# A change to a kernel

A Trainium2 kernel in raw Bass. Each change is traced through the code before it is run; then its result is given, and at the end why.

## The inputs

From the reference program:

~~~python
kernel_name = 'mk_adj_resnorm_d2_adj_r2_647bff'
_drawn_inputs = setup_inputs
def setup_inputs(seed: int=0):
    np.random.seed(seed)
    _w = jnp.asarray
    def _rec_inputs():
        import jax
        import jax.numpy as jnp
        _gk = jax.random.key(seed)
        x = -0.0002928 + 1 * jax.random.normal(jax.random.fold_in(_gk, 1), (2048, 512), jnp.float32)
        _w = (1.0 + jnp.arange(2048, dtype=jnp.float32)) ** (-0.5)
        _w = _w / _w.mean()
        _pij = jnp.clip(0.0078125 * _w[:, None] * _w[None, :], 0.0, 1.0)
        _a = jax.random.uniform(jax.random.fold_in(_gk, 2), (2048, 2048)) < _pij
        _af = _a.astype(jnp.float32)
        adj = _af
        return (x, adj)
    x, adj = _rec_inputs()
    def _L0_gnn_setup():
        import jax, jax.numpy as jnp
        import numpy as np
        N = 2048
        D_IN = 512
        H = 16
        DH = D_IN // H
        ALPHA = 0.2
        MASK_VAL = -65500.0
        key = jax.random.key(seed)
        ks = jax.random.split(key, 7)
        x = jax.random.normal(ks[0], (N, D_IN), dtype=jnp.float32)
        adj = jax.random.randint(ks[1], (N, N), 0, 2).astype(jnp.float32)
        s = 1.0 / np.sqrt(D_IN)
        W_seq = jax.random.normal(ks[2], (D_IN, D_IN), dtype=jnp.float32) * s
        a1 = jax.random.normal(ks[3], (DH,), dtype=jnp.float32) / np.sqrt(DH)
        a2 = jax.random.normal(ks[4], (DH,), dtype=jnp.float32) / np.sqrt(DH)
        W_out = jax.random.normal(ks[5], (D_IN, D_IN), dtype=jnp.float32) * s
        b_out = jax.random.normal(ks[6], (D_IN,), dtype=jnp.float32) * 0.01
        return {'x': x, 'adj': adj, 'W_seq': W_seq, 'a1': a1, 'a2': a2, 'W_out': W_out, 'b_out': b_out}
    _L0_gnn_all = _L0_gnn_setup()
    _L0_gnn_in = {k: v for k, v in _L0_gnn_all.items() if k in ('W_seq', 'a1', 'a2', 'W_out', 'b_out')}
    del _L0_gnn_all
    def _L1_gnn_setup():
        import jax, jax.numpy as jnp
        import numpy as np
        N = 4096
        D = 512
        def adjacent_mat(adj):
            adj = adj + jnp.eye(adj.shape[0], dtype=adj.dtype)
            deg = jnp.sum(adj, axis=1)
            dinv = jnp.where(deg > 0, deg ** (-0.5), 0.0).astype(adj.dtype)
            return dinv[:, None] * adj * dinv[None, :]
        key = jax.random.key(seed)
        k1, k2 = jax.random.split(key)
        x = jax.random.normal(k1, (N, D), dtype=jnp.float32)
        Coefficient2 = 1e-08 * jnp.ones((N, N), dtype=jnp.float32)
        A = jax.random.uniform(k2, (N, N), dtype=jnp.float32)
        return {'x': x, 'Coefficient2': Coefficient2, 'A': A}
    _L1_gnn_all = _L1_gnn_setup()
    _L1_gnn_in = {k: v for k, v in _L1_gnn_all.items() if k in ()}
    del _L1_gnn_all
    return {'x': x, 'adj': adj, 'L0_gnn_W_seq': _L0_gnn_in['W_seq'], 'L0_gnn_a1': _L0_gnn_in['a1'], 'L0_gnn_a2': _L0_gnn_in['a2'], 'L0_gnn_W_out': _L0_gnn_in['W_out'], 'L0_gnn_b_out': _L0_gnn_in['b_out']}
def setup_inputs(seed=0):
    import zlib
    import numpy as np
    out = dict(_drawn_inputs(seed))
    spreads = {}
    factors = {}
    for name, (base, spread) in spreads.items():
        noise = np.random.default_rng([zlib.crc32(name.encode()), seed]).standard_normal(out[name].shape)
        drawn = base * np.exp(spread * noise) if base else spread * noise
        out[name] = jnp.asarray(drawn.astype(out[name].dtype))
    for name, factor in factors.items():
        out[name] = (out[name] * factor).astype(out[name].dtype)
    return out
~~~

## The kernel

This version passes the check below. Parts that the changes do not touch are left out, as marked.

~~~python
import numpy as np
# ... lines 2 to 8 stand in the diff
    N, D = x.shape
    NT = N // P
    H = 16
    DH = D // H
    DV = DH + 1
    KC = D // P
    SLOPE = 0.2
    EPS = 1e-5
    BIG = 2.0 ** 60
    SPLIT = 2.0 ** 11
    UNSPLIT = 1.0 / SPLIT
    TOP = 2.0 ** 14
# ... lines 21 to 34 stand in the diff
        def sb(name, shape, dt):
            return ctx.enter_context(nc.sbuf_tensor(name, shape, dt))
        def sem(name):
            return ctx.enter_context(nc.semaphore(name))
        MT = sb("MT", [P, NT, N], bf16)
        SEQ = sb("SEQ", [P, NT, H, DV], f32)
        X1 = SEQ[:, :, :, :].rearrange("p t h d -> p t (h d)")
        RG = sb("RG", [P, 8192], f32)
        adj_f = RG[:, 0:2 * N].rearrange("p (u n) -> p u n", u=2)
        G = RG[:, :].bitcast(bf16).rearrange("p (s n) -> p s n", s=NG)
# ... lines 45 to 51 stand in the diff
        WS = RZ[:, 4096:6144].rearrange("p (k d) -> p k d", k=KC)
        xs = RZ[:, 6144:7168].rearrange("p (u d) -> p u d", u=2)
        xT = RZ[:, 7168:8192].rearrange("p (u d) -> p u d", u=2)
        WO = RZ[:, 4096:6144].rearrange("p (k d) -> p k d", k=KC)
        wk = RZ[:, 0:4096].rearrange("p (b u d) -> p b u d", b=4, u=2)
        hT, xr, vv, ee = wk[:, 0], wk[:, 1], wk[:, 2], wk[:, 3]
        wk2 = RZ[:, 6144:8192].rearrange("p (b u d) -> p b u d", b=2, u=2)
        rr, v2x = wk2[:, 0], wk2[:, 1]
        PNB = 2 * NT * 6 * DV
        RP = sb("RP", [P, 3 * NT * P], f32)
        assert PNB // 2 + NT * 5 * DV <= 3 * NT * P
        PN = RP[:, 0:PNB // 2].bitcast(f16).rearrange("p (u t c d) -> p u t c d", u=2, t=NT, c=6)
        o = PNB // 2
        T = RP[:, o:o + NT * 2 * DV].rearrange("p (t e d) -> p t e d", t=NT, e=2)
        o += NT * 2 * DV
        V2 = RP[:, o:o + NT * 2 * DV].rearrange("p (t e d) -> p t e d", t=NT, e=2)
        o += NT * 2 * DV
# ... lines 69 to 74 stand in the diff
        HC = W5[:, 2:4, :]
        s1T = W5[0:H, :, :].rearrange("p k d -> p (k d)")
        lw, yw = W5[:, 0:2, :], W5[:, 2:4, :]
        idf = sb("idf", [P, P], f32)
        idb = sb("idb", [P, P], bf16)
        id2 = sb("id2", [P, P], bf16)
        mone = sb("mone", [P, 1], f32)
        ones = sb("ones", [P, NT], bf16)
# ... lines 83 to 93 stand in the diff
        EMP = sb("EMP", [P, NT], f32)
        DINV = sb("DINV", [P, NT], f32)
        DSX = sb("DSX", [P, NT], f32)
        DSZ = sb("DSZ", [P, NT], f32)
        DSL = sb("DSL", [P, NT], f32)
        NEr = sb("NEr", [NT, P], bf16)
        RD = sb("RD", [P, NT], f32)
        AV = sb("AV", [P, 2, DH], f32)
        WA = sb("WA", [P, KC, 2 * H], f32)
        bst = sb("bst", [P, 2, 6], f32)
        mv = sb("mv", [P, 2, 2], f32)
        vps = sb("vps", [P, 2], f32)
        rstd = sb("rstd", [P, 2], f32)
        mhalf = sb("mhalf", [P, NT], f32)
        RMAX = bass.bass_isa.ReduceOp.max
        pb = [ctx.enter_context(nc.psum_tensor(f"bank{i}", [P, 512], f32)) for i in range(8)]
        consts = sem("consts")
        wseq_in = sem("wseq_in")
        a_in = sem("a_in")
        x_in = [sem(f"x_in{u}") for u in range(2)]
        adj_in = [sem(f"adj_in{u}") for u in range(2)]
        xT_ps = sem("xT_ps")
        xT_sb = sem("xT_sb")
# ... lines 117 to 119 left out
        seq_sb = sem("seq_sb")
        s_sb = sem("s_sb")
        adjb_done = sem("adjb_done")
        mask_done = sem("mask_done")
        col_ps = sem("col_ps")
        mtA_ps = sem("mtA_ps")
        mtB_ps = sem("mtB_ps")
        mtA_sb = sem("mtA_sb")
        mtB_sb = sem("mtB_sb")
# ... lines 129 to 135 stand in the diff
        s1T_sb = sem("s1T_sb")
        s1_stored = sem("s1_stored")
        texp_in = sem("texp_in")
        texp_out = sem("texp_out")
        tabs_done = sem("tabs_done")
# ... lines 141 to 148 left out
        pn_ready = sem("pn_ready")
        z_ready = sem("z_ready")
        g_ready = sem("g_ready")
        g_used = sem("g_used")
        lo_out = sem("lo_out")
        bank_free = sem("bank_free")
# ... lines 155 to 157 left out
        deg_done = sem("deg_done")
# ... lines 159 to 190 left out
        class Steps:
            def __init__(self, s):
                self.s, self.n, self.made = s, 0, 0
            def mark(self, ins):
                ins.then_inc(self.s, 1)
                self.n = self.n + 1
                self.made = self.made + 1
            def wait(self, eng):
                eng.wait_ge(self.s, self.n)
            def enter(self, i, start, per):
                self.base, self.start, self.per, self.made = self.n, start, per, 0
                self.n = i * per + (self.base - start * per)
            def leave(self, end):
                assert self.made == self.per
                self.n = self.base + (end - self.start) * self.per
        block = ctx.enter_context(nc.Block())
        DS = bass.ds
        def sums(b, n):
# ... lines 209 to 231 stand in the diff
            sp.dma_start(nonempty_row.rearrange("(t p) -> t p", p=P), NEr[:, :]).then_inc(ne_stored, 16)
            sp.wait_ge(s1_stored, 16)
# ... lines 234 to 249 stand in the diff
            sp.dma_start(BB, b_out.rearrange("(o d) -> o d", o=1).broadcast_to([P, D])).then_inc(bb_in, 16)
            def load_xr(t, u):
                sp.dma_start(xr[:, u, :], x[DS(t * P, P), :]).then_inc(xr_in[u], 16)
            def load_ap(t, u):
                sp.dma_start(APN[:, u, :, :],
                             adj.rearrange("(t p) i -> p t i", p=P)[:, :, DS(t * P, P)]).then_inc(ap_in[u], 16)
            sp.wait_ge(g_ready, H * NT)
            for u in range(2):
                load_xr(u, u)
            sp.wait_ge(g_used, H * NT + NG)
            sp.wait_ge(hid_done, H)
            for u in range(2):
                load_ap(u, u)
            with sp.Fori(1, NT // 2) as p:
                for u in range(2):
                    t = p * 2 + u
                    sp.wait_ge(var_done, t - 1)
                    load_xr(t, u)
            with sp.Fori(1, NT // 2) as p:
                for u in range(2):
                    t = p * 2 + u
                    sp.wait_ge(s2_done, t - 1)
                    load_ap(t, u)
            with sp.Fori(0, NT // 2) as p:
                for u in range(2):
                    t = p * 2 + u
                    sp.wait_ge(out_ready, t + 1)
                    sp.dma_start(out[DS(t * P, P), :], yw[:, u, :]).then_inc(out_st[u], 16)
            for u in range(2):
                sp.wait_ge(out_st[u], 16 * (NT // 2))
        @block.gpsimd
        def _(gp):
            own = Steps(pool)
            own.mark(gp.memset(idf[:, :], 0.0))
            own.mark(gp.memset(idb[:, :], 0.0))
            own.mark(gp.memset(id2[:, :], 0.0))
            own.mark(gp.memset(mone[:, :], -1.0))
# ... lines 287 to 299 stand in the diff
                if not first:
                    gp.wait_ge(g_used, h * NT + (NG - NT))
# ... lines 302 to 307 stand in the diff
                    gp.tensor_tensor(V2[:, :, e, :], seq_h, w, ALU.mult).then_inc(v2_ready, 1)
            def combine(h, first=False):
                gp.wait_ge(bank_free, h * NB + 2 * NB)
                for e, tab in enumerate((AA, BBT)):
                    w = tab[:, DS(h, 1), :].rearrange("p o t -> p (o t)").unsqueeze(2).broadcast_to([P, NT, DV])
                    own.mark(gp.tensor_tensor(T[:, :, e, :], T[:, :, e, :], w, ALU.mult))
                own.wait(gp)
                if not first:
                    gp.wait_ge(hid_done, h)
                gp.tensor_tensor(ND[:, :, :], T[:, :, 0, :], T[:, :, 1, :], ALU.add).then_inc(comb_ready, 1)
# ... lines 318 to 320 left out
            gp.wait_ge(deg_done, 1)
            gp.tensor_tensor(DINV[:, :], DINV[:, :], mhalf[:, :], ALU.pow).then_inc(pow_done, 1)
# ... lines 323 to 335 left out
            def rstd_of(t, u, ready, done):
                gp.wait_ge(ready, t + 1)
                gp.tensor_tensor(rstd[:, u:u + 1], vps[:, u:u + 1], mhalf[:, 0:1], ALU.pow).then_inc(done, 1)
            def x_minus_1(t, u):
                gp.wait_ge(xr_in[u], (t - u) * 8 + 16)
                gp.tensor_tensor(xr[:, u, :], xr[:, u, :], mone[:, :].broadcast_to([P, D]), ALU.add).then_inc(xm_done, 1)
# ... lines 342 to 346 left out
            own.wait(gp)
            own.mark(gp.tensor_tensor(S2P[:, 0, :, :], APN[:, 0, :, :], MT[:, :, 0:P], ALU.add))
            own.wait(gp)
            gp.tensor_tensor(S2P[:, 0, 0, :], S2P[:, 0, 0, :], id2[:, :], ALU.add).then_inc(s2_done, 1)
            rstd_of(0, 0, var_done, rstd_done)
            rstd_of(1, 1, var_done, rstd_done)
            with gp.Fori(1, NT // 2) as p:
                for u in range(2):
                    x_minus_1(p * 2 + u, u)
                    rstd_of(p * 2 + u, u, var_done, rstd_done)
            with gp.Fori(0, NT // 2) as p:
                for u in range(2):
                    rstd_of(p * 2 + u, u, var2_done, rstd2_done)
# ... lines 360 to 366 stand in the diff
                    last = tr(pb[u][:, k * P:(k + 1) * P], xs[:, u, k * P:(k + 1) * P], idf[:, :])
                last.then_inc(xT_ps, 1)
            def seq_product(t, u, bank_used=True, bank4_used=True, wa=False):
                pe.wait_ge(xT_sb, t + 1)
# ... lines 371 to 377 stand in the diff
                if bank4_used:
                    pe.wait_ge(s_sb, t)
                for k in range(KC):
                    last = mm(pb[4][:, 0:2 * H], xT[:, u, k * P:(k + 1) * P], WA[:, k, :], start=(k == 0), stop=(k == KC - 1))
                last.then_inc(s_ps, 1)
            def mask_tiles(t, u, banks_used=True):
                pe.wait_ge(adjb_done, t + 1)
                for j in range(NT):
                    last = mm(pb[7][:, j:j + 1], adj_b[:, u, j * P:(j + 1) * P], ones[:, 0:1], start=False, stop=True,
                              skip_group_check=True)
                last.then_inc(col_ps, 1)
                pe.wait_ge(mask_done, t + 1)
# ... lines 390 to 395 stand in the diff
                        last = tr(bk[:, jj * P:(jj + 1) * P], mask_b[:, u, j * P:(j + 1) * P], idb[:, :])
                    last.then_inc(ps, 1)
# ... lines 398 to 403 stand in the diff
            seq_product(1, 1, False)
            x_transpose(2, 0)
            mask_tiles(1, 1)
            with pe.Fori(1, NT // 2 - 1) as p:
                for u in range(2):
# ... lines 409 to 418 left out
            pe.wait_ge(seq_sb, NT)
            for t in range(NT):
                last = tr(pb[t // 4][0:H, (t % 4) * P:(t % 4 + 1) * P], S1[:, :, t], idf[:, :])
                if t % 4 == 3:
                    last.then_inc(s1T_ps, 1)
            tr(pb[4][0:NT, 0:P], EMP[:, :], idf[:, :]).then_inc(ne_ps, 1)
            pe.wait_ge(s1T_sb, KC)
            pe.wait_ge(ne_sb, 1)
# ... lines 427 to 450 stand in the diff
                for k in range(KC):
                    last = tr(pb[u][:, k * P:(k + 1) * P], HC[:, u, k * P:(k + 1) * P], idf[:, :])
                last.then_inc(hT_ps, 1)
            def out_product(t, u, bank_used=True):
                pe.wait_ge(hT_sb, t + 1)
                if bank_used:
                    pe.wait_ge(v_added, t - 1)
                for k in range(KC):
                    last = mm(pb[2 + u][:, :], hT[:, u, k * P:(k + 1) * P], WO[:, k, :], start=(k == 0), stop=(k == KC - 1))
                last.then_inc(o_ps, 1)
# ... lines 461 to 478 left out
            def product(t, u, free, free_at, ready, moving, done, each=None):
# ... lines 480 to 482 left out
                for j in range(NT):
                    if each is not None:
                        pe.wait_ge(each, j + 1)
                    for l in range(2):
                        last = mm(pb[4 + 2 * u + l][:, :], S2P[:, u, j, :], moving[:, l, j, :],
                                  start=(j == 0), stop=(j == NT - 1))
                last.then_inc(done, 1)
# ... lines 490 to 497 left out
            with pe.Fori(1, NT // 2) as p:
# ... lines 499 to 502 left out
        def _(sc):
            A = nc.scalar.activation
            def cast_adj(t, u, fresh=False):
                sc.wait_ge(adj_in[u], (t - u) * 8 + 16)
                if not fresh:
                    sc.wait_ge(col_ps, t - 1)
                    sc.wait_ge(mask_done, t - 1)
# ... lines 510 to 517 stand in the diff
            cast_adj(0, 0, True)
            cast_adj(1, 1, True)
            evacuate(0, 0)
            with sc.Fori(1, NT // 2) as p:
                for u in range(2):
                    cast_adj(p * 2 + u, u)
                    evacuate(p * 2 + (u - 1), 1 - u)
            evacuate(NT - 1, 1)
            for k in range(KC):
                sc.wait_ge(s1T_ps, k + 1)
                A(s1T[:, k * 512:(k + 1) * 512], pb[k][0:H, :], ACT.Copy, scale=-BIG).then_inc(s1T_sb, 1)
            sc.wait_ge(texp_in, 1)
            A(FF, EE, ACT.Exp, scale=SLOPE).then_inc(act, 1)
            A(AA, AA, ACT.Exp, scale=1.0 - SLOPE).then_inc(act, 1)
            A(BBT, BBT, ACT.Exp, scale=SLOPE - 1.0).then_inc(act, 1)
            sc.wait_ge(act, 3)
            A(EE, EE, ACT.Exp).then_inc(texp_out, 1)
            def low_sums(h, first=False):
                sc.wait_ge(g_used, h * NT + (NT + NG))
                if not first:
                    sc.wait_ge(comb_ready, h)
                for b in range(NB):
                    n = min(IB, NT - b * IB)
                    A(T[:, b * IB:b * IB + n, :, :], sums(b, n)[:, :, :, 1, :], ACT.Copy, scale=UNSPLIT).then_inc(lo_out, 1)
# ... lines 542 to 548 stand in the diff
                    if j in ACTZ:
                        n = ACTZ.index(j)
                        if n >= NZ:
                            sc.wait_ge(g_ready, h * NT + (ACTZ[n - NZ] + 1))
# ... lines 553 to 572 stand in the diff
                if not fresh:
                    sc.wait_ge(o_ps, t - 1)
                A(hT[:, u, :], pb[u][:, :], ACT.Copy).then_inc(hT_sb, 1)
            def copy_hid(t, u, fresh=False):
                if not fresh:
                    sc.wait_ge(hT_ps, t - 1)
                A(HC[:, u, :].rearrange("p (h d) -> p h d", d=DH),
                  SEQ[:, DS(t, 1), :, 0:DH].rearrange("p o h d -> p (o h) d"), ACT.Copy).then_inc(hc_done, 1)
            def elu_exp(t, u):
                sc.wait_ge(v_added, t + 1)
                A(ee[:, u, :], vv[:, u, :], ACT.Exp).then_inc(ex_done, 1)
            def high_x(t, u):
                sc.wait_ge(v2x_done, t + 1)
                A(XH[:, 0, DS(t, 1), :].rearrange("p o d -> p (o d)"), v2x[:, u, :], ACT.Copy, scale=UNSPLIT).then_inc(xh_done, 1)
            sc.wait_ge(g_ready, H * NT)
            sc.wait_ge(hid_done, H)
            sc.wait_ge(g_used, H * NT + NG)
            copy_hid(0, 0, True)
            copy_hid(1, 1, True)
            move_hT(0, 0, True)
            copy_hid(2, 0)
            move_hT(1, 1, True)
            def first_layer(t, u, n=None):
                if n is None or n < NT - 1:
# ... lines 597 to 612 stand in the diff
                if not fresh:
                    sc.wait_ge(yv_done, t - 1)
                A(lw[:, u, :], pb[5 + 2 * u][:, :], ACT.Copy, scale=DSL[:, DS(t, 1)]).then_inc(yl_done, 1)
            def high_z(t, u):
                sc.wait_ge(yv_done, t + 1)
                A(ZH[:, 0, DS(t, 1), :].rearrange("p o d -> p (o d)"), yw[:, u, :], ACT.Copy, scale=UNSPLIT).then_inc(zh_done, 1)
            sc.wait_ge(xl_done, NT)
# ... lines 620 to 622 left out
            with sc.Fori(1, NT // 2) as p:
# ... lines 624 to 626 left out
            def low_o(t, u, free, free_at):
                sc.wait_ge(o2_ps, t + 1)
                sc.wait_ge(free, free_at)
                A(lw[:, u, :], pb[5 + 2 * u][:, :], ACT.Copy, scale=UNSPLIT / ZS).then_inc(ol_done, 1)
            for u in range(2):
                low_o(u, u, yv_done, NT)
            with sc.Fori(1, NT // 2) as p:
                for u in range(2):
                    low_o(p * 2 + u, u, ov_done, p * 2 + (u - 1))
        @block.vector
        def _(ve):
            V = nc.vector
# ... lines 639 to 644 stand in the diff
                own.wait(ve)
# ... lines 646 to 655 stand in the diff
                own.mark(V.tensor_scalar(EMP[:, DS(t, 1)], RS[:, u:u + 1], 0.0, None, ALU.is_equal))
                V.tensor_copy(ROW[:, DS(t, 1)], RS[:, u:u + 1]).then_inc(row_done, 1)
                own.wait(ve)
                if not fresh:
                    ve.wait_ge(mtB_ps, t - 1)
                V.tensor_scalar(mask_b[:, u, :], adj_b[:, u, :], EMP[:, DS(t, 1)], None, ALU.max).then_inc(mask_done, 1)
                ve.wait_ge(s_ps, t + 1)
                V.tensor_copy(TAB[:, 0:2, :, DS(t, 1)].rearrange("p e h o -> p e (h o)"),
# ... lines 664 to 673 stand in the diff
            move_xT(0, 0, True)
            prologue_tile(0, 0, fresh=True, more_fresh=True)
            prologue_tile(1, 1, fresh=True)
            with ve.Fori(1, NT // 2 - 1) as p:
                own.enter(p, 1, 2)
                for u in range(2):
                    prologue_tile(p * 2 + u, u)
# ... lines 681 to 690 stand in the diff
            ve.wait_ge(row_done, NT)
            own.mark(V.tensor_tensor(ROW[:, :], pb[7][:, 0:NT], ROW[:, :], ALU.add))
            own.wait(ve)
# ... lines 694 to 702 stand in the diff
            own.mark(V.tensor_scalar(BBT, AA, 0.0, None, ALU.max))
            own.wait(ve)
            own.mark(V.tensor_scalar(AA, AA, 0.0, None, ALU.min))
            own.wait(ve)
            V.tensor_scalar(S2, S2, BIG, None, ALU.mult).then_inc(texp_in, 1)
            own.mark(V.tensor_copy(SEQ[:, :, :, DH], VM[:, :].unsqueeze(1).broadcast_to([P, NT, H])))
            own.mark(V.reciprocal(RV[:, :], VM[:, :]))
            own.wait(ve)
            own.mark(V.tensor_scalar(RV[:, :], RV[:, :], TOP * SPLIT, None, ALU.mult))
            own.wait(ve)
            rvb = RV[:, :].unsqueeze(2).broadcast_to([P, H, NT])
            ve.wait_ge(texp_out, 1)
            own.mark(V.tensor_tensor(EE, EE, rvb, ALU.mult))
            own.mark(V.tensor_tensor(FF, FF, rvb, ALU.mult))
            own.wait(ve)
            V.memset(RD[:, :], 1.0).then_inc(tabs_done, 1)
            def low_operands(h, u):
# ... lines 720 to 722 left out
                own.wait(ve)
                V.tensor_scalar(PN[:, u, :, 2:4, :].rearrange("p t c d -> p t (c d)"),
                                PN[:, u, :, 4:6, :].rearrange("p t c d -> p t (c d)"), -1.0, None, ALU.mult).then_inc(pn_ready, 1)
            def high_sums(h):
                for b in range(NB):
                    n = min(IB, NT - b * IB)
                    ve.wait_ge(lo_out, h * NB + (b + 1))
                    V.tensor_tensor(T[:, b * IB:b * IB + n, :, :], sums(b, n)[:, :, :, 0, :], T[:, b * IB:b * IB + n, :, :],
                                    ALU.add).then_inc(bank_free, 1)
            def hidden_head(h):
                ve.wait_ge(comb_ready, h + 1)
                own.mark(V.reciprocal(RD[:, :], ND[:, :, DH]))
                own.wait(ve)
                V.scalar_tensor_tensor(SEQ[:, :, DS(h, 1), 0:DH].rearrange("p t o d -> p t (o d)"), ND[:, :, 0:DH],
                                       VM[:, DS(h, 1)], RD[:, :].unsqueeze(2).broadcast_to([P, NT, DH]),
                                       ALU.mult, ALU.mult).then_inc(hid_done, 1)
            def att_head(h, u, first=False, last=False):
                ve.wait_ge(s1b_in[u], (h - u) * 8 + 16)
                ve.wait_ge(kb_ready, h + 1)
                for j in range(NT):
                    s = (u * NT + j) % NG
                    ve.wait_ge(g_used, h * NT + (j + 1))
                    if j in ACTZ:
                        n = ACTZ.index(j)
                        ve.wait_ge(z_ready, h * NV + (n + 1))
                        V.tensor_tensor(G[:, s, :], Z[:, (u * NV + n) % NZ, :], MT[:, j, :], ALU.min).then_inc(g_ready, 1)
                    else:
                        V.scalar_tensor_tensor(G[:, s, :], S1B[:, u, :], KB[:, u, j:j + 1], MT[:, j, :],
                                               ALU.is_lt, ALU.mult).then_inc(g_ready, 1)
                    if j == AT_SUMS and not first:
                        high_sums(h - 1)
                    if j == AT_LOW and not last:
                        low_operands(h + 1, 1 - u)
                    if j == AT_HID and not first:
                        hidden_head(h - 1)
# ... lines 758 to 809 left out
            def first_layer(t, u, n=None):
                if n is None or n < NT:
                    add_bias(t, u)
                if n is None or 3 <= n:
                    low_x(t - 3, 1 - u)
                def before():
                    if n is None or 2 <= n < NT + 2:
                        normalise(t - 2, u)
                if n is None or 1 <= n <= NT:
                    elu_and_add(t - 1, 1 - u, before)
                else:
                    before()
# ... lines 822 to 874 left out
            def o_sum(t, u, between, fresh=False):
# ... lines 876 to 879 left out
                own.wait(ve)
                V.tensor_tensor(yw[:, u, :], yw[:, u, :], X1[:, DS(t, 1), 0:D].rearrange("p o d -> p (o d)"), ALU.add).then_inc(ov_done, 1)
                ve.wait_ge(ov_done, t + 1)
                norm_stats(yw[:, u, :], u, var2_done, between)
            def o_norm(t, u):
                ve.wait_ge(rstd2_done, t + 1)
                V.tensor_scalar(yw[:, u, :], yw[:, u, :], mv[:, u, 0:1], rstd[:, u:u + 1], ALU.subtract, ALU.mult).then_inc(out_ready, 1)
# ... lines 887 to 901 left out
def kernel(**inputs):
    import numpy as _np
    import concourse.bacc as _bacc
    from concourse import mybir as _mybir
    from concourse.bass_utils import run_bass_kernel_spmd as _run
    nc = _bacc.Bacc("TRN2", target_bir_lowering=False, num_devices=1)
    arrays, args = {}, []
    for name in _INS:
        a = _np.ascontiguousarray(inputs[name])
        arrays[f"in_{name}_dram"] = a
        args.append(nc.dram_tensor(f"in_{name}_dram", a.shape, _mybir.dt.from_np(a.dtype), kind="ExternalInput").ap())
    for i, (shape, dtype) in enumerate(_OUTS):
        dt = _mybir.dt.from_np(_np.dtype(dtype))
# ... lines 915 to 920 stand in the diff
~~~

## The check

Each version is built for the chip and then run in the instruction-level simulator with its race detector on. The run must end, and the outputs must be finite and agree with the reference within bounds. A version can fail by a data race, a semaphore race, a deadlock, NaN or inf, wrong values, a read of memory that it has not written, or a refusal by the build. The simulator fills memory that was never written with NaN and refuses most reads of bytes that still belong to an earlier tile.

## Change 1, to the kernel above

~~~diff
--- before.py
+++ after.py
@@ -2,7 +2,7 @@
 import concourse.bass as bass
 from concourse import mybir
 from contextlib import ExitStack
-def gat_then_normalised_adjacency(nc, x, adj, w_seq, a1, a2, w_out, b_out, out, s1_rows, nonempty_row):
+def gat_then_normalised_adjacency(nc, x, adj, w_seq, a1, a2, w_out, b_out, out, s1_rows, nonempty_row, xt_tiles):
     f32, bf16, f16 = mybir.dt.float32, mybir.dt.bfloat16, mybir.dt.float16
     ALU, ACT, AX = mybir.AluOpType, mybir.ActivationFunctionType, mybir.AxisListType
     P = 128
@@ -21,14 +21,19 @@
     XS = 2.0 ** 9
     ZS = 2.0 ** 4
     NG = 8
-    NZ = 4
+    NZ = 3
+    HP = 4
+    PAIRS = (H - HP) // 2
+    CP = 2 * DH
+    SEQ_AT = (4, 5, 7, 8, 10, 11, 13, 14)
     DIRECT = (3, 7, 11, 15)
     NV = NT - len(DIRECT)
     IB = 3
     NB = -(-NT // IB)
     HALF = NT // 2
+    assert len(SEQ_AT) == HALF
     ACTZ = [j for j in range(NT) if j not in DIRECT]
-    AT_SUMS, AT_HIGH, AT_LOW, AT_HID = 5, 8, 10, 13
+    AT_SEQ, AT_SUMS, AT_HIGH, AT_LOW, AT_HID = 4, 5, 8, 10, 13
     assert (2 * NV) % NZ == 0 and (2 * NT) % NG == 0
     ctx = ExitStack()
     with ctx:
@@ -45,7 +50,8 @@
         XH = RG[:, :].bitcast(f16).rearrange("p (l t d) -> p l t d", l=2, t=NT)
         RZ = sb("RZ", [P, 8192], f32)
         ZH = RZ[:, :].bitcast(f16).rearrange("p (l t d) -> p l t d", l=2, t=NT)
-        Z = RZ[:, 0:4096].bitcast(bf16).rearrange("p (s n) -> p s n", s=NZ)
+        Z = RZ[:, 0:NZ * N // 2].bitcast(bf16).rearrange("p (s n) -> p s n", s=NZ)
+        XT2 = RZ[:, NZ * N // 2:NZ * N // 2 + 2 * D].rearrange("p (u d) -> p u d", u=2)
         S1B = RZ[:, 4096:8192].rearrange("p (u n) -> p u n", u=2)
         adj_b = RZ[:, 0:2048].bitcast(bf16).rearrange("p (u n) -> p u n", u=2)
         mask_b = RZ[:, 2048:4096].bitcast(bf16).rearrange("p (u n) -> p u n", u=2)
@@ -69,6 +75,9 @@
         ND = RP[:, o:o + NT * DV].rearrange("p (t d) -> p t d", t=NT)
         APN = RP[:, 0:2 * NT * P].rearrange("p (u t i) -> p u t i", u=2, t=NT)
         S2P = RP[:, 2 * NT * P:3 * NT * P].bitcast(bf16).rearrange("p (u t i) -> p u t i", u=2, t=NT)
+        WP = sb("WP", [P, KC, CP], f32)
+        WSQ = RG[:, 4096:4096 + KC * D].rearrange("p (k d) -> p k d", k=KC)
+        XSQ = RG[:, 6144:6144 + D]
         W5 = sb("W5", [P, 4, D], f32)
         WAtmp = W5[:, :, :].rearrange("p k (h d) -> p (k h) d", d=DH)
         BB = W5[:, 0, :]
@@ -83,11 +92,15 @@
         NEB = sb("NEB", [P, N], bf16)
         TAB = sb("TAB", [P, 6, H, NT], f32)
         S1, S2, EE, FF, AA, BBT = (TAB[:, i] for i in range(6))
-        VMT = T[:, :, 0, 0:H]
+        XN = sb("XN", [P, NT], f32)
+        XM = sb("XM", [P, 2], f32)
         VM = sb("VM", [P, H], f32)
-        C2 = sb("C2", [P, H], f32)
+        RMX = sb("RMX", [P, H + 1], f32)
+        C2 = RMX[:, 0:H]
         RV = sb("RV", [P, H], f32)
-        red = sb("red", [P, 2, H], f32)
+        red = sb("red", [P, H + 1], f32)
+        onesf = sb("onesf", [P, P], f32)
+        half = sb("half", [P, H], f32)
         KB = sb("KB", [P, 2, NT], f32)
         RS = sb("RS", [P, 2], f32)
         ROW = sb("ROW", [P, NT], f32)
@@ -129,7 +142,16 @@
         dve = sem("dve_step")
         pool = sem("pool_step")
         act = sem("act_step")
-        vm_done = sem("vm_done")
+        wsq_done = sem("wsq_done")
+        wn_ps = sem("wn_ps")
+        wn_max = sem("wn_max")
+        wn_done = sem("wn_done")
+        xn_done = sem("xn_done")
+        xT_st = [sem(f"xT_st{u}") for u in range(2)]
+        xt2_in = [sem(f"xt2_in{u}") for u in range(2)]
+        wp_in = sem("wp_in")
+        seqp_ps = sem("seqp_ps")
+        seqp_sb = sem("seqp_sb")
         red_done = sem("red_done")
         allred = sem("allred")
         s1T_ps = sem("s1T_ps")
@@ -209,23 +231,31 @@
             return pb[b][:, 0:n * 4 * DV].rearrange("p (i e l d) -> p i e l d", i=n, e=2, l=2)
         @block.sync
         def _(sp):
+            def load_x(t, u):
+                sp.dma_start(xs[:, u, :], x[DS(t * P, P), :]).then_inc(x_in[u], 16)
+            load_x(0, 0)
             sp.dma_start(WS, w_seq.rearrange("(k p) d -> p k d", p=P)).then_inc(wseq_in, 16)
             for i, a in enumerate((a1, a2)):
                 sp.dma_start(AV[:, i, :], a.rearrange("(o d) -> o d", o=1).broadcast_to([P, DH])).then_inc(a_in, 16)
-            def load_x(t, u):
-                sp.dma_start(xs[:, u, :], x[DS(t * P, P), :]).then_inc(x_in[u], 16)
+            load_x(1, 1)
             def load_adj(t, u):
                 sp.dma_start(adj_f[:, u, :], adj[DS(t * P, P), :]).then_inc(adj_in[u], 16)
+            def store_xT(t, u):
+                sp.wait_ge(xT_sb, t + 1)
+                sp.dma_start(xt_tiles[:, DS(t, 1), :].rearrange("p o d -> p (o d)"), xT[:, u, :]).then_inc(xT_st[u], 16)
             for u in range(2):
-                load_x(u, u)
                 load_adj(u, u)
             with sp.Fori(1, NT // 2) as p:
                 for u in range(2):
                     t = p * 2 + u
+                    sp.wait_ge(xn_done, t - 1)
                     sp.wait_ge(xT_ps, t - 1)
                     load_x(t, u)
                     sp.wait_ge(adjb_done, t - 1)
                     load_adj(t, u)
+                    store_xT(t - 2, u)
+            for u in range(2):
+                store_xT(NT - 2 + u, u)
             sp.wait_ge(s1T_sb, KC)
             sp.dma_start(s1_rows[:, :], s1T).then_inc(s1_stored, 16)
             sp.wait_ge(ne_sb, 1)
@@ -234,16 +264,40 @@
             def load_s1(h, u):
                 sp.dma_start(S1B[:, u, :], s1_rows[DS(h, 1), :].broadcast_to([P, N])).then_inc(s1b_in[u], 16)
             sp.wait_ge(s_ps, NT)
+            sp.wait_ge(xn_done, NT)
+            for u in range(2):
+                sp.wait_ge(xT_st[u], 16 * (NT // 2))
             load_s1(0, 0)
             load_s1(1, 1)
             sp.wait_ge(ne_stored, 16)
             sp.dma_start(NEB[:, :], nonempty_row.rearrange("(o n) -> o n", o=1).broadcast_to([P, N])).then_inc(ne_in, 16)
-            with sp.Fori(1, H // 2) as p:
-                for u in range(2):
-                    h = p * 2 + u
-                    sp.wait_ge(z_ready, h * NV - NV)
-                    sp.wait_ge(g_ready, h * NT - NT)
-                    load_s1(h, u)
+            def next_s1(h, u):
+                sp.wait_ge(z_ready, h * NV - NV)
+                sp.wait_ge(g_ready, h * NT - NT)
+                load_s1(h, u)
+            def load_xt2(t):
+                sp.dma_start(XT2[:, t % 2, :], xt_tiles[:, t, :]).then_inc(xt2_in[t % 2], 16)
+            def load_wp(q):
+                sp.dma_start(WP[:, :, :], w_seq.rearrange("(k p) d -> p k d", p=P)[:, :, DS(q * CP, CP)]).then_inc(wp_in, 16)
+            sp.wait_ge(mtA_ps, NT)
+            sp.wait_ge(mtB_ps, NT)
+            load_wp(HP // 2)
+            for t in range(NT):
+                if t >= 2:
+                    sp.wait_ge(seqp_ps, t - 1)
+                load_xt2(t)
+                if t % HALF == HALF - 1:
+                    next_s1(2 + t // HALF, t // HALF)
+            with sp.Fori(1, PAIRS) as p:
+                sp.wait_ge(seqp_ps, p * NT)
+                load_wp(p + HP // 2)
+                for t in range(NT):
+                    sp.wait_ge(seqp_ps, p * NT + (t - 1))
+                    load_xt2(t)
+                    if t % HALF == HALF - 1:
+                        next_s1(p * 2 + (2 + t // HALF), t // HALF)
+            for h in range(2 * PAIRS + 2, H):
+                next_s1(h, h % 2)
             sp.wait_ge(z_ready, (H - 1) * NV)
             sp.wait_ge(g_ready, (H - 1) * NT)
             sp.dma_start(WO, w_out.rearrange("(k p) d -> p k d", p=P)).then_inc(wout_in, 16)
@@ -287,13 +341,18 @@
             gp.memset(ones[:, :], 1.0).then_inc(consts, 1)
             gp.memset(MT[:, 0, 0:P], 0.0).then_inc(consts, 1)
             gp.memset(mhalf[:, :], -0.5).then_inc(consts, 1)
+            own.mark(gp.memset(half[:, :], 0.5))
+            gp.memset(onesf[:, :], 1.0).then_inc(consts, 1)
             own.wait(gp)
             for m, one in ((idf, 1.0), (idb, 1.0), (id2, 2.0)):
                 gp.affine_select(out=m[:, :], in_=m[:, :], compare_op=ALU.not_equal, fill=one, base=0,
                                  pattern=[[-1, P]], channel_multiplier=1).then_inc(consts, 1)
+            gp.wait_ge(wn_max, 1)
+            gp.tensor_tensor(VM[:, :], VM[:, :], half[:, :], ALU.pow).then_inc(wn_done, 1)
             gp.wait_ge(red_done, 2)
-            gp.partition_all_reduce(VM[:, :], red[:, 0, :], P, RMAX).then_inc(allred, 1)
-            gp.partition_all_reduce(C2[:, :], red[:, 1, :], P, RMAX).then_inc(allred, 1)
+            own.mark(gp.partition_all_reduce(RMX[:, :], red[:, :], P, RMAX))
+            own.wait(gp)
+            gp.tensor_tensor(XM[:, 1:2], RMX[:, H:H + 1], half[:, 0:1], ALU.pow).then_inc(allred, 1)
             def prep(h, u, first=False):
                 if not (first and u == 0):
                     gp.wait_ge(pn_ready, h)
@@ -302,6 +361,7 @@
                     gp.wait_ge(z_ready, h * NV - NV)
                     gp.wait_ge(g_ready, h * NT - NT)
                 gp.tensor_copy(KB[:, u, :], S2[:, DS(h, 1), :].rearrange("p o t -> p (o t)")).then_inc(kb_ready, 1)
+                gp.wait_ge(seqp_sb, h + (2 - u))
                 seq_h = SEQ[:, :, DS(h, 1), :].rearrange("p t o d -> p t (o d)")
                 for e, tab in enumerate((EE, FF)):
                     w = tab[:, DS(h, 1), :].rearrange("p o t -> p (o t)").unsqueeze(2).broadcast_to([P, NT, DV])
@@ -360,7 +420,7 @@
         @block.tensor
         def _(pe):
             mm, tr = nc.tensor.matmul, nc.tensor.transpose
-            pe.wait_ge(consts, 6)
+            pe.wait_ge(consts, 7)
             def x_transpose(t, u):
                 pe.wait_ge(x_in[u], (t - u) * 8 + 16)
                 for k in range(KC):
@@ -371,7 +431,7 @@
                 if bank_used:
                     pe.wait_ge(seq_sb, t - 1)
                 for k in range(KC):
-                    last = mm(pb[2 + u][:, :], xT[:, u, k * P:(k + 1) * P], WS[:, k, :], start=(k == 0), stop=(k == KC - 1))
+                    last = mm(pb[2 + u][:, 0:HP * DH], xT[:, u, k * P:(k + 1) * P], WS[:, k, 0:HP * DH], start=(k == 0), stop=(k == KC - 1))
                 last.then_inc(seq_ps, 1)
                 if wa:
                     pe.wait_ge(wa_done, 1)
@@ -390,6 +450,8 @@
                 for half, (ps, evacuated, bank) in enumerate(((mtA_ps, mtA_sb, 5), (mtB_ps, mtB_sb, 6))):
                     if banks_used:
                         pe.wait_ge(evacuated, t)
+                    elif half:
+                        pe.wait_ge(wn_max, 1)
                     bk = pb[bank][:, :].bitcast(bf16)
                     for jj in range(HALF):
                         j = half * HALF + jj
@@ -398,6 +460,10 @@
             mm(pb[7][:, 0:NT], MT[:, 0, 0:P], ones[:, :], start=True, stop=True, skip_group_check=True)
             x_transpose(0, 0)
             pe.wait_ge(wseq_in, 16)
+            pe.wait_ge(wsq_done, 1)
+            for k in range(KC):
+                last = mm(pb[6][:, :], onesf[:, :], WSQ[:, k, :], start=(k == 0), stop=(k == KC - 1))
+            last.then_inc(wn_ps, 1)
             seq_product(0, 0, False, False, wa=True)
             x_transpose(1, 1)
             mask_tiles(0, 0, False)
@@ -427,24 +493,42 @@
             pe.wait_ge(mtA_sb, NT)
             pe.wait_ge(mtB_sb, NT)
             pe.sem_inc(g_used, NG)
-            with pe.Fori(0, H // 2) as p:
-                for u in range(2):
-                    h = p * 2 + u
-                    pe.wait_ge(pn_ready, h + 1)
-                    for j in range(NT):
-                        s = (u * NT + j) % NG
-                        pe.wait_ge(g_ready, h * NT + (j + 1))
-                        for i in range(NT):
-                            bank, c = i // IB, (i % IB) * 4 * DV
-                            if j == 0 and i % IB == 0:
-                                pe.wait_ge(bank_free, h * NB + (bank + 1))
-                            mm(pb[bank][:, c:c + 4 * DV], G[:, s, i * P:(i + 1) * P],
-                               PN[:, u, j, 0:4, :].rearrange("p c d -> p (c d)"),
-                               start=(j == 0 and i % IB == 0), stop=(j == NT - 1), skip_group_check=True)
-                            last = mm(pb[bank][:, c + 2 * DV:c + 4 * DV], MT[:, j, i * P:(i + 1) * P],
-                                      PN[:, u, j, 4:6, :].rearrange("p c d -> p (c d)"),
-                                      start=False, stop=(j == NT - 1), skip_group_check=True)
-                        last.then_inc(g_used, 1)
+            def seq_tile(p, u, n):
+                if n == 0:
+                    pe.wait_ge(seqp_sb, p * 2 + (1 + u))
+                    if u == 0:
+                        pe.wait_ge(wp_in, p * 16 + 16)
+                pe.wait_ge(xt2_in[n % 2], p * (8 * NT) + (16 * (HALF * u + n) // 2 - 8 * (n % 2) + 16))
+                for k in range(KC):
+                    last = mm(pb[6 + u][:, n * CP:(n + 1) * CP], XT2[:, n % 2, k * P:(k + 1) * P], WP[:, k, :],
+                              start=(k == 0), stop=(k == KC - 1))
+                last.then_inc(seqp_ps, 1)
+            def att_head(p, u, seq):
+                h = p * 2 + u
+                pe.wait_ge(pn_ready, h + 1)
+                for j in range(NT):
+                    s = (u * NT + j) % NG
+                    pe.wait_ge(g_ready, h * NT + (j + 1))
+                    for i in range(NT):
+                        bank, c = i // IB, (i % IB) * 4 * DV
+                        if j == 0 and i % IB == 0:
+                            pe.wait_ge(bank_free, h * NB + (bank + 1))
+                        mm(pb[bank][:, c:c + 4 * DV], G[:, s, i * P:(i + 1) * P],
+                           PN[:, u, j, 0:4, :].rearrange("p c d -> p (c d)"),
+                           start=(j == 0 and i % IB == 0), stop=(j == NT - 1), skip_group_check=True)
+                        last = mm(pb[bank][:, c + 2 * DV:c + 4 * DV], MT[:, j, i * P:(i + 1) * P],
+                                  PN[:, u, j, 4:6, :].rearrange("p c d -> p (c d)"),
+                                  start=False, stop=(j == NT - 1), skip_group_check=True)
+                    last.then_inc(g_used, 1)
+                    if seq and j in SEQ_AT:
+                        seq_tile(p, u, SEQ_AT.index(j))
+            pe.wait_ge(deg_done, 1)
+            with pe.Fori(0, PAIRS) as p:
+                for u in range(2):
+                    att_head(p, u, True)
+            with pe.Fori(PAIRS, H // 2) as p:
+                for u in range(2):
+                    att_head(p, u, False)
             pe.wait_ge(hid_done, H)
             pe.wait_ge(wout_in, 16)
             def hid_transpose(t, u):
@@ -510,8 +594,8 @@
                 A(adj_b[:, u, :], adj_f[:, u, :], ACT.Copy, accum_out=RS[:, u:u + 1]).then_inc(adjb_done, 1)
             def evacuate(t, u):
                 sc.wait_ge(seq_ps, t + 1)
-                A(SEQ[:, DS(t, 1), :, 0:DH].rearrange("p o h d -> p (o h) d"),
-                  pb[2 + u][:, :].rearrange("p (h d) -> p h d", d=DH), ACT.Copy).then_inc(seq_sb, 1)
+                A(SEQ[:, DS(t, 1), 0:HP, 0:DH].rearrange("p o h d -> p (o h) d"),
+                  pb[2 + u][:, 0:HP * DH].rearrange("p (h d) -> p h d", d=DH), ACT.Copy).then_inc(seq_sb, 1)
                 sc.wait_ge(mtA_ps, t + 1)
                 A(MT[:, 0:HALF, DS(t * P, P)],
                   pb[5][:, :].bitcast(bf16).rearrange("p (j i) -> p j i", i=P), ACT.Copy).then_inc(mtA_sb, 1)
@@ -542,7 +626,12 @@
             def high_operands(h, u):
                 sc.wait_ge(v2_ready, h * 2 + 2)
                 A(PN[:, u, :, 0:5:4, :], V2[:, :, :, :], ACT.Copy, scale=UNSPLIT).then_inc(hi_ready, 1)
-            def att_head(h, u, lows=2, first=False, last=False):
+            def move_seq(h, u):
+                v = 1 - u
+                sc.wait_ge(seqp_ps, h * HALF)
+                A(SEQ[:, v * HALF:(v + 1) * HALF, DS(h + (2 + u), 2), 0:DH],
+                  pb[6 + v][:, :].rearrange("p (t h d) -> p t h d", t=HALF, h=2), ACT.Copy).then_inc(seqp_sb, 1)
+            def att_head(h, u, lows=2, seq=True, first=False, last=False):
                 sc.wait_ge(s1b_in[u], (h - u) * 8 + 16)
                 sc.wait_ge(kb_ready, h + 1)
                 for j in range(NT):
@@ -553,20 +642,24 @@
                         elif not first:
                             sc.wait_ge(g_ready, h * NT + (ACTZ[n - NZ] + 1 - NT))
                         A(Z[:, (u * NV + n) % NZ, :], S1B[:, u, :], ACT.Relu, bias=KB[:, u, j:j + 1], scale=-1.0).then_inc(z_ready, 1)
+                    if j == AT_SEQ and seq:
+                        move_seq(h, u)
                     if j == AT_SUMS and lows:
                         low_sums(h - 1, first=(lows == 1))
                     if j == AT_HIGH and not last:
                         high_operands(h + 1, 1 - u)
             sc.wait_ge(mtA_ps, NT)
             sc.wait_ge(mtB_ps, NT)
+            sc.wait_ge(seq_sb, NT)
+            sc.sem_inc(seqp_sb, 2)
             high_operands(0, 0)
-            att_head(0, 0, lows=0, first=True)
+            att_head(0, 0, lows=0, seq=False, first=True)
             att_head(1, 1, lows=1)
-            with sc.Fori(1, H // 2 - 1) as p:
+            with sc.Fori(1, PAIRS) as p:
                 for u in range(2):
                     att_head(p * 2 + u, u)
-            att_head(H - 2, 0)
-            att_head(H - 1, 1, last=True)
+            for h in range(2 * PAIRS, H):
+                att_head(h, h % 2, seq=(h == 2 * PAIRS), last=(h == H - 1))
             low_sums(H - 1)
             def move_hT(t, u, fresh=False):
                 sc.wait_ge(hT_ps, t + 1)
@@ -597,16 +690,17 @@
                     move_hT(t + 1, 1 - u)
                 if n is None or n < NT - 2:
                     copy_hid(t + 2, u)
+                if n is None or n >= 3:
+                    high_x(t - 3, 1 - u)
                 if n is None or n < NT:
                     elu_exp(t, u)
-                if n is None or n >= 2:
-                    high_x(t - 2, u)
             elu_exp(0, 0)
-            first_layer(1, 1, 1)
-            with sc.Fori(1, NT // 2 - 1) as p:
+            for t in range(1, 4):
+                first_layer(t, t % 2, t)
+            with sc.Fori(2, NT // 2 - 1) as p:
                 for u in range(2):
                     first_layer(p * 2 + u, u)
-            for t in range(NT - 2, NT + 2):
+            for t in range(NT - 2, NT + 3):
                 first_layer(t, t % 2, t)
             def low_y(t, u, fresh=False):
                 sc.wait_ge(y_ps, t + 1)
@@ -639,6 +733,7 @@
             own = Steps(dve)
             ve.wait_ge(wseq_in, 16)
             ve.wait_ge(a_in, 32)
+            V.tensor_tensor(WSQ, WS, WS, ALU.mult).then_inc(wsq_done, 1)
             ws_v = WS.rearrange("p k (h d) -> p (k h) d", d=DH)
             for i in range(2):
                 own.mark(V.tensor_tensor(WAtmp, ws_v, AV[:, i, :].unsqueeze(1).broadcast_to([P, KC * H, DH]), ALU.mult))
@@ -646,10 +741,13 @@
                 own.mark(V.tensor_reduce(WA[:, :, i * H:(i + 1) * H], WAtmp, AX.X, ALU.add))
                 own.wait(ve)
             V.memset(KB[:, :, :], 0.0).then_inc(wa_done, 1)
+            ve.wait_ge(wn_ps, 1)
+            V.tensor_reduce(VM[:, :], pb[6][:, :].rearrange("p (h d) -> p h d", d=DH), AX.X, ALU.max).then_inc(wn_max, 1)
             def move_xT(t, u, fresh=False):
                 ve.wait_ge(xT_ps, t + 1)
                 if not fresh:
                     ve.wait_ge(s_ps, t - 1)
+                    ve.wait_ge(xT_st[u], (t - u) * 8)
                 V.tensor_copy(xT[:, u, :], pb[u][:, :]).then_inc(xT_sb, 1)
             def prologue_tile(t, u, fresh=False, more=True, more_fresh=False):
                 ve.wait_ge(adjb_done, t + 1)
@@ -664,10 +762,8 @@
                               pb[4][:, 0:2 * H].rearrange("p (e h) -> p e h", e=2)).then_inc(s_sb, 1)
                 if more:
                     move_xT(t + 1, 1 - u, more_fresh)
-                ve.wait_ge(seq_sb, t + 1)
-                V.tensor_reduce(VMT[:, DS(t, 1), :].rearrange("p o h -> p (o h)"),
-                                SEQ[:, DS(t, 1), :, 0:DH].rearrange("p o h d -> p (o h) d"), AX.X, ALU.max,
-                                apply_absolute_value=True).then_inc(vm_done, 1)
+                V.tensor_tensor_reduce(out=XSQ, in0=xs[:, u, :], in1=xs[:, u, :], scale=1.0, scalar=0.0,
+                                       op0=ALU.mult, op1=ALU.add, accum_out=XN[:, DS(t, 1)]).then_inc(xn_done, 1)
                 ve.wait_ge(mtB_ps, t + 1)
                 V.tensor_copy(MT[:, HALF:NT, DS(t * P, P)],
                               pb[6][:, :].bitcast(bf16).rearrange("p (j i) -> p j i", i=P)).then_inc(mtB_sb, 1)
@@ -681,10 +777,10 @@
                 own.leave(NT // 2 - 1)
             prologue_tile(NT - 2, 0)
             prologue_tile(NT - 1, 1, more=False)
-            ve.wait_ge(vm_done, NT)
-            V.tensor_reduce(red[:, 0, :], VMT.rearrange("p t h -> p h t"), AX.X, ALU.max).then_inc(red_done, 1)
+            ve.wait_ge(xn_done, NT)
+            V.tensor_reduce(red[:, H:H + 1], XN[:, :], AX.X, ALU.max).then_inc(red_done, 1)
             ve.wait_ge(s_sb, NT)
-            V.tensor_reduce(red[:, 1, :], S2, AX.X, ALU.max).then_inc(red_done, 1)
+            V.tensor_reduce(red[:, 0:H], S2, AX.X, ALU.max).then_inc(red_done, 1)
             ve.wait_ge(ne_ps, 1)
             V.tensor_scalar(NEr[:, :], pb[4][0:NT, 0:P], -1.0, 1.0, ALU.mult, ALU.add).then_inc(ne_sb, 1)
             ve.wait_ge(col_ps, NT)
@@ -694,9 +790,10 @@
             own.mark(V.tensor_scalar(ROW[:, :], ROW[:, :], 0.5, 1.0, ALU.mult, ALU.add))
             own.wait(ve)
             V.tensor_scalar(DINV[:, :], ROW[:, :], 1e-30, None, ALU.max).then_inc(deg_done, 1)
-            ve.wait_ge(allred, 2)
-            c2b = C2[:, :].unsqueeze(2).broadcast_to([P, H, NT])
-            own.mark(V.tensor_scalar(VM[:, :], VM[:, :], 1e-30, None, ALU.max))
+            ve.wait_ge(allred, 1)
+            ve.wait_ge(wn_done, 1)
+            c2b = C2.unsqueeze(2).broadcast_to([P, H, NT])
+            own.mark(V.tensor_scalar(VM[:, :], VM[:, :], XM[:, 1:2], 1e-30, ALU.mult, ALU.max))
             own.mark(V.tensor_tensor(EE, S2, c2b, ALU.subtract))
             own.mark(V.tensor_tensor(AA, S1, c2b, ALU.add))
             own.wait(ve)
@@ -915,6 +1012,7 @@
         args.append(nc.dram_tensor(f"out_{i}_dram", shape, dt, kind="ExternalOutput").ap())
     args.append(nc.dram_tensor("s1_rows_dram", (16, 2048), _mybir.dt.float32, kind="Internal").ap())
     args.append(nc.dram_tensor("nonempty_dram", (2048,), _mybir.dt.bfloat16, kind="Internal").ap())
+    args.append(nc.dram_tensor("xt_tiles_dram", (128, 16, 512), _mybir.dt.float32, kind="Internal").ap())
     gat_then_normalised_adjacency(nc, *args)
     r = _run(nc, [arrays], core_ids=[0])
     return r.results[0]["out_0_dram"]
~~~

### Trace

Step 1. Hunks in order.
- Signature: a DRAM scratch `xt_tiles` is added.
- Constants: NZ 4→3, HP=4, PAIRS=6, CP=64, SEQ_AT (8 places), AT_SEQ=4.
- RZ: Z shrinks to words 0:3072, and XT2 takes 3072:4096.
- New SBUF views and tensors: WP, WSQ (RG 4096:6144), XSQ (RG 6144:6656), XN, XM, RMX, onesf, half; `red` changes shape and C2 becomes a view of RMX. VMT goes.
- Semaphores: vm_done goes; wsq_done, wn_*, xn_done, xT_st, xt2_in, wp_in, seqp_ps and seqp_sb come.
- sync: x loads are reordered, xT tiles are stored to DRAM and reloaded as XT2, and w_seq slices go to WP.
- gpsimd: consts, pow, one all-reduce, and a new wait in `prep`.
- tensor: consts 7, norm matmul into bank 6, a 128-column seq product, `seq_tile` into banks 6 and 7.
- scalar: narrower `evacuate`, `move_seq`, `sem_inc(seqp_sb, 2)`, `high_x` shifted by one.
- vector: WSQ, VM, XSQ/XN, VM scaled by XM.
- `kernel`: the DRAM tensor (128, 16, 512).

Step 2. SBUF total, in bytes per partition. MT 65536, SEQ 33792, RG 32768, RZ 32768, RP 24576, WP 1024 and W5 8192 make 198656. The identities, mone and ones (1060), NEB 4096 and TAB 6144 bring 209956. XN 64, XM 8, VM 64, RMX 68, RV 64, red 68, onesf 512, half 64, KB 128, RS 8 and ROW 64 bring 211068. Five [P, NT] tensors 320, NEr 256, RD 64, AV 256, WA 512, bst 48, mv 16, vps and rstd 16, and mhalf 64 bring 212620. Against about 208 KiB (some 212,800), about 200 remain; rounding each tensor to 32 bytes takes about that much. It fits narrowly.

Step 3. Does XT2 collide with `mask_b`? `mask_b[:,1]` is RZ 3072:4096, the same words. sync waits `mtA_ps` and `mtB_ps` at NT before any `load_xt2`, so the last mask transposes have been done. `load_s1` overwrites WS, xs and xT; it waits s_ps NT, xn_done NT and both xT_st at 128, which covers their readers.

Step 4. The prologue's new waits. sync for t=2 waits xn_done 1; tile 0 supplies it after `move_xT(1)`, which needs only x tile 1, loaded up front. `move_xT(2)` waits xT_st[0] ≥ 16, and `store_xT(0)` is issued in the t=2 trip. At t=3, xn_done 2 needs tile 1 past `move_xT(2)`, hence store 0, already issued. Middle trip t=8: xn_done 7 needs tile 6 past `move_xT(7)`, and so load 7 and store 5, both issued at t=7. No cycle there.

Step 5. Bank 6 at the start. PE waits wsq_done, writes bank 6 and increments wn_ps; vector reduces it and increments wn_max. PE reuses bank 6 for mask tile 0 only after `elif half: pe.wait_ge(wn_max, 1)`. The vector engine reaches its wn_ps wait before `move_xT(0)`, while PE sends wn_ps before its xT_sb wait. consts gains one increment and the printed wait becomes 7.

Step 6. XSQ is rewritten each tile on vector. For tiles up to 14, `move_xT(t+1)` passes only after load t+1, which waits on the earlier xn_done. For 14→15, the EMP mark and `own.wait(ve)` in tile 15 lie between on a strict FIFO engine. That leaves no suspicion of weight.

Step 7. Scale of VM: max column norm times max row norm bounds |seq| by Cauchy-Schwarz, looser than the true maximum by a small factor. RV is formed from the same VM, and the ones column holds VM too, so the ratio stays consistent.

Step 8. The seq pipeline, PE side. `seq_tile` with n=0 waits seqp_sb ≥ p*2+1+u: 1 and 2 for p=0, both given by `sc.sem_inc(seqp_sb, 2)`; 3 and 4 for p=1. For t=8u+n the xt2_in threshold is 8t−8(t%2)+16 plus 128 per pair, matching the loads.

Step 9. The seq pipeline, scalar side. `move_seq(1,1)` waits seqp_ps 8, takes bank 6 and writes heads 4,5 of tiles 0–7; seqp_sb becomes 3. `move_seq(2,0)` waits 16, takes bank 7 and writes heads 4,5 of tiles 8–15; seqp_sb becomes 4. After `move_seq(h)` the count is 2+h. Calls run for h=1 to 12, as `seq=(h == 2 * PAIRS)` ends them. The final count is 14.

Step 10. Who waits on it in gpsimd? `gp.wait_ge(seqp_sb, h + (2 - u))` stands in `prep(h, u)`, before the two multiplications that increment v2_ready. The callers of `prep` are in lines left out. Inside it, `KB[:, u, :]` is filled from S2 row h, and both readers use `KB[:, u, j:j + 1]` with `(h - u) * 8 + 16` on s1b_in, so u is h's parity. Thresholds: h=0→2, h=1→2, h=2→4, h=3→4, h=4→6, h=14→16.

Step 11. Can threshold 4 for h=2 be met? Heads 2 and 3 come from the prologue and need no move at all; heads 4 and 5 would need count 4, yet 6 is asked. Follow scalar: after `sem_inc` the count is 2; `high_operands(0, 0)` passes on `prep(0)`, and `att_head(0, 0)` with seq=False asks at j=8 for `high_operands(1, 1)`, which `prep(1)` serves at threshold 2.

Next comes `att_head(1, 1)`: at j=4 `move_seq(1,1)` raises the count to 3. At j=8 it runs `high_operands(2, 0)`, whose first line is `sc.wait_ge(v2_ready, h * 2 + 2)`, that is 6. v2_ready stands at 4 after heads 0 and 1; the missing two come from `prep(2, 0)`, which waits seqp_sb ≥ 4. Count 4 comes only from `move_seq(2, 0)` at j=4 of `att_head(2, 0)`, later in scalar's own stream.

Step 12. Can anything break the circle? The printed increments of seqp_sb are the `sem_inc` and `move_seq` alone, both on scalar, and scalar stands at the v2_ready wait. kb_ready is incremented before the gpsimd wait, but that releases only the start of head 2. Vector stops for pn_ready work on head 2, since `low_operands` needs those V2 values, and PE stops for pn_ready. Even without this circle, `prep(14)` would want 16 of a count that ends at 14.

Step 13. Remaining places. `high_x` at t−3 keeps NT calls (n=3 to 18). Banks 0–5 hold the sums, so 6 and 7 are free; bank 7's read by vector precedes deg_done, on which PE waits. These come to nothing worse.

Step 14. Weighing. The wait in `prep` asks two more than its data needs, and at head 2 gpsimd and scalar wait on each other on every schedule. No race was found ahead of it. The forecast is a hang in the attention phase.

Verdict before the run: it deadlocks (chance of passing: 5 in 100).

### Result

The version deadlocked.

~~~text
DeadlockException: Deadlock detected!
simulate(): machine quiescent with 52 timeline(s) still parked — deadlock:
  core 0 I-166: parked on SemWait { wait: SyncWait { sync_type: semaphore, id: 134, ant_name: Some("seqp_ps"), wait_mode: sem_ge_imm, wait_value: Some(13), wait_reg: None }, receive_overhead_ns: 0 }
  core 0 I-2062: parked on SemWait { wait: SyncWait { sync_type: semaphore, id: 155, ant_name: Some("g_ready"), wait_mode: sem_ge_reg, wait_value: None, wait_reg: Some("PE_tmp_2059") }, receive_overhead_ns: 29 }
~~~

## Trying a fix

Steps 11 and 12 found it: the message's `seqp_ps` 13 is sync's wait before tile 14, with PE parked on `g_ready` after head 1's j=8. A repair can count four prologue heads as four, shifting PE's bank thresholds equally, so `prep(0)` still waits for evacuation.

~~~diff
--- before.py
+++ after.py
@@ -496,5 +496,5 @@
             def seq_tile(p, u, n):
                 if n == 0:
-                    pe.wait_ge(seqp_sb, p * 2 + (1 + u))
+                    pe.wait_ge(seqp_sb, p * 2 + (3 + u))
                     if u == 0:
                         pe.wait_ge(wp_in, p * 16 + 16)
@@ -652,5 +652,5 @@
             sc.wait_ge(mtB_ps, NT)
             sc.wait_ge(seq_sb, NT)
-            sc.sem_inc(seqp_sb, 2)
+            sc.sem_inc(seqp_sb, 4)
             high_operands(0, 0)
             att_head(0, 0, lows=0, seq=False, first=True)
~~~

`prep` finds 4 for heads 2 and 3; `move_seq(2, 0)` brings 6 for head 4, and the twelfth move brings 16 for head 14. PE asks 5 after move 1 and 6 after move 2, so bank reuse stays guarded. No space changes. The risk is a fault in the later heads or the output phase, which the hang kept from running, or lost precision from the looser bound; both look modest. Chance of passing: 85 in 100.

The patched version passed the check.

The patched version passes, so the hang is gone and no second fault showed behind it; it was not run on a chip. The patch cures the fault: each head's `prep` now waits for exactly the moves that fill its columns, and `prep(0)` still waits for the evacuation. No wait asks for more moves than it did in the failed version, and PE's shifted threshold still asks for the same moves before a bank is reused. The exactness rests on `u` being the head's parity, since the callers of `prep` are not printed.

## Why change 1 failed

The deciding rule is in the code: an in-order stream cannot pass a wait fed by its own later instruction. Before the change `evacuate` filled all the heads of SEQ in the prologue, so `prep`, which already waited on counts such as `g_ready` from the attention loop, needed no move of SEQ from it, and no such circle could form. A chip would hang as well.

The trace in hindsight. The forecast was right, and by the real cause; step 11 decided it. Step 12 has two false places: "Vector stops for pn_ready work on head 2" and "PE stops for pn_ready". Vector has not reached AT_LOW at j=10; it stops at j=9 of head 1 on z_ready ≥ 12+8=20. PE stops in head 1 on g_ready, as the message shows. The circle itself stands.

The result settles that the left-out callers of `prep` do not break it. The second fault, head 14 asking 16 of a count that ends at 14, is absent from the patched version: the count now starts at 4 and ends at 16.

To carry over. When a software pipeline gets a new semaphore wait, tabulate its threshold per trip against the producer's count at that moment, and check that no increment which the threshold still needs sits behind a wait that the waiter feeds only once it has passed; check the last threshold against the final count too.
